# A change to a kernel

A Trainium2 kernel in Tile. Each change is traced through the code before it is run; then its result is given, and at the end why.

## The inputs

The reference program's inputs, by name, type and shape:

~~~text
x: float32 [2, 256, 64, 64]
L0_conv_gn_gamma: float32 [256]
L0_conv_gn_beta: float32 [256]
L0_conv_w_qkv: float32 [768, 256]
L0_conv_w_proj: float32 [256, 256]
L0_conv_b_proj: float32 [256]
L1_conv_W: float32 [256, 4]
L1_conv_b: float32 [256]
L2_conv_w1: float32 [64, 256]
L2_conv_bn1_g: float32 [64]
L2_conv_bn1_b: float32 [64]
L2_conv_bn1_m: float32 [64]
L2_conv_bn1_v: float32 [64]
L2_conv_woff: float32 [27, 64, 3, 3]
L2_conv_boff: float32 [27]
L2_conv_w2: float32 [64, 64, 3, 3]
L2_conv_dcn_b: float32 [64]
L2_conv_bn2_g: float32 [64]
L2_conv_bn2_b: float32 [64]
L2_conv_bn2_m: float32 [64]
L2_conv_bn2_v: float32 [64]
L2_conv_w3: float32 [256, 64]
L2_conv_bn3_g: float32 [256]
L2_conv_bn3_b: float32 [256]
L2_conv_bn3_m: float32 [256]
L2_conv_bn3_v: float32 [256]
L3_conv_gn1_g: float32 [256]
L3_conv_gn1_b: float32 [256]
L3_conv_dw1: float32 [256, 1, 7, 7]
L3_conv_pw1: float32 [18, 256, 1, 1]
L3_conv_pwb1: float32 [18]
L3_conv_w1: float32 [256, 256, 3, 3]
L3_conv_b1: float32 [256]
L3_conv_gn2_g: float32 [256]
L3_conv_gn2_b: float32 [256]
L3_conv_dw2: float32 [256, 1, 7, 7]
L3_conv_pw2: float32 [18, 256, 1, 1]
L3_conv_pwb2: float32 [18]
L3_conv_w2: float32 [256, 256, 3, 3]
L3_conv_b2: float32 [256]
~~~

## The kernel

This version passes the check below. Parts that the changes do not touch are left out, as marked.

~~~python
import heapq
import itertools
from collections import deque
from contextlib import ExitStack
import concourse.bass as bass
import concourse.tile as tile
from concourse import mybir
from concourse.bass_utils import run_bass_kernel_spmd
from concourse.masks import make_identity
F32 = mybir.dt.float32
BF16 = mybir.dt.bfloat16
I32 = mybir.dt.int32
AF = mybir.ActivationFunctionType
ALU = mybir.AluOpType
AX = mybir.AxisListType
PSUM = bass.MemoryType.PSUM
DRAM = bass.MemoryType.DRAM
P = 128
B, C, H, W = 2, 256, 64, 64
HW = H * W
NB = HW // 512
CM = 64
# ... lines 23 to 29 stand in the diff
V_DCNB, V_BOFF, V_PWB = 22, 23, 24
V_GN_G, V_GN_B, V_CB = (26, 32), (28, 34), (30, 36)
V_COLS = 38
class Bank:
    def __init__(self, pool, put_off=False):
        self.pool, self.put_off, self.late = pool, put_off, deque()
    def __call__(self, shape):
        self.flush()
        return self.pool.tile(shape, F32, name="pm")
    def later(self, f):
        if self.put_off:
            self.late.append(f)
        else:
            f()
    def flush(self):
        while self.late:
            self.late.popleft()()
class Net:
    def __init__(self, ctx, tc, a, out):
        self.tc, self.nc, self.a, self.out = tc, tc.nc, a, out
        nc = self.nc
        const = ctx.enter_context(tc.tile_pool(name="const", bufs=1))
        self.small = ctx.enter_context(tc.tile_pool(name="small", bufs=2))
        dram = ctx.enter_context(tc.tile_pool(name="dram", bufs=1, space=DRAM))
# ... lines 54 to 59 left out
        self.later = [(self.sel, a["sel"]), (self.shift, a["shift"])]
        self.img2, self.img3, self.x2d = [], [], []
        self.xn_d, self.xa_d = [], []
        for b in range(B):
            self.img2.append(dram.tile([GH * GW, 2 * CM], F32, name=f"img2_{b}"))
            self.img3.append(dram.tile([GH * GW, 2 * C], F32, name=f"img3_{b}"))
            self.x2d.append(dram.tile([C, HW], F32, name=f"x2d_{b}"))
            self.xn_d.append(dram.tile([C, HW], F32, name=f"xn_{b}"))
            self.xa_d.append(dram.tile([C, HW], F32, name=f"xa_{b}"))
        self.pos_d = dram.tile([C, HW], F32, name="pos_d")
        self.samp_d = [dram.tile([4 * K2 * P, 4 * C], F32, name=f"samp_d{i}") for i in range(EARLY)]
        self.sample = lambda: False
        self.early = {}
# ... lines 73 to 109 left out
    def norm_stats(self):
        return self.small.tile([P, 2, NB, self.nc.vector.BN_STATS_DIM], F32, name="gn_stats")
# ... lines 112 to 142 left out
    def attention(self, bott):
        tc, nc, a = self.tc, self.nc, self.a
        with ExitStack() as ctx:
            wp = ctx.enter_context(tc.tile_pool(name="att_w", bufs=1))
            xp = ctx.enter_context(tc.tile_pool(name="att_x", bufs=4))
            qp = ctx.enter_context(tc.tile_pool(name="att_q", bufs=2))
            kp = ctx.enter_context(tc.tile_pool(name="att_k", bufs=5))
            vp = ctx.enter_context(tc.tile_pool(name="att_v", bufs=6))
            ep = ctx.enter_context(tc.tile_pool(name="att_e", bufs=4))
            etp = ctx.enter_context(tc.tile_pool(name="att_et", bufs=2))
            work = ctx.enter_context(tc.tile_pool(name="att_work", bufs=2))
            one = ctx.enter_context(tc.tile_pool(name="att_one", bufs=1))
            bt = bott.pools(ctx)
            psc = ctx.enter_context(tc.tile_pool(name="att_sc", bufs=2, space=PSUM))
            ptp = ctx.enter_context(tc.tile_pool(name="att_tt", bufs=2, space=PSUM))
            pav = ctx.enter_context(tc.tile_pool(name="att_av", bufs=1, space=PSUM))
            pms = ctx.enter_context(tc.tile_pool(name="att_pm", bufs=1, space=PSUM))
# ... lines 160 to 162 left out
            held = []
            def block(src, i, t=None, pool=xp, name="xb"):
                if t is None:
# ... lines 166 to 169 left out
            rest, pos = (etp.tile([P, 8, 2, 256], F32, name="et") for _ in range(2))
            rest = rest.rearrange("p (i j u) h n -> p i j (u h n)", i=4, j=2)
            pos = pos.rearrange("p m h n -> p (m h n)")[:, : 16 * P].rearrange(
                "p (n c) -> p n c", c=P
            )
            wpos = vp.tile([P, 8, P], F32, name="v").rearrange("p m c -> p (m c)")[:, :C]
            first = []
            for i in range(NB):
                t = xp.tile([P, 2, 512], F32, name="xb") if i < 4 else rest[:, i - 4]
                nc.sync.dma_start(t, rows(a["x"][0])[:, :, 512 * i : 512 * i + 512])
                first.append(t)
                if i == 1:
                    for j in range(2):
                        at = slice(64 * j, 64 * j + 5)
                        nc.sync.dma_start(wpos[at], a["wpos"])
                        nc.sync.dma_start(pos[at], a["pos"][:, :, P * j : P * j + P])
# ... lines 186 to 189 left out
            wproj = one.tile([P, 2, C], F32, name="wproj")
            self.later.append((wproj, a["wproj"]))
# ... lines 192 to 208 left out
            def prepare(b):
                for coef in stats_of(b, (block(a["x"][b], i) for i in range(NB))):
                    yield True
                for i in range(NB):
                    normalize(b, i, coef, block(a["x"][b], i))
                    yield True
            def make_q(u, i, x, dst):
# ... lines 216 to 229 left out
                ps.later(copy)
# ... lines 231 to 256 left out
            def position_term(i):
                pt = psc.tile([P, 2, 512], F32, name="sc")
                for n in range(2):
                    for ob in range(2):
                        at = slice(64 * ob, 64 * ob + 5)
                        nc.tensor.matmul(
                            pt[:, ob, n * C : (n + 1) * C],
                            lhsT=pos[at, 2 * i + n, :],
# ... lines 265 to 268 left out
                t = kp.tile([P, 2, 512], F32, name="k")
                nc.scalar.copy(t, pt)
                nc.sync.dma_start(rows(self.pos_d)[:, :, 512 * i : 512 * i + 512], t)
            def begin():
# ... lines 273 to 276 left out
                zero = one.tile([P, 4, 256], F32, name="f")
# ... lines 278 to 283 left out
                for c in range(4):
# ... lines 285 to 289 left out
                    k[0].append(kp.tile([P, 2, 512], F32, name="k"))
# ... lines 291 to 295 left out
                    v[0].append(vp.tile([P, 8, P], F32, name="v"))
# ... lines 297 to 312 left out
                for t, src in self.later:
# ... lines 314 to 318 left out
            def due(at, f):
                own.setdefault(at, deque()).append(f)
            def plan_unit(u):
                n0 = u * per_unit
                x = {}
                def load(key, i, b):
                    x.setdefault(key, []).append(block(self.xn_d[b], i, *held))
                b = units[u][0]
                for i in range(1, NB):
# ... lines 328 to 337 left out
                def key(c, h):
                    if h == 0:
                        k.setdefault(u + 1, []).append(kp.tile([P, 2, 512], F32, name="k"))
                    pk = ps([P, 512])
                    keys(u + 1, h, x[c], pk)
                    ps.later(lambda: nc.scalar.copy(k[u + 1][c][:, h, :], pk))
                def value(c, j):
                    if j == 0:
                        v.setdefault(u + 1, []).append(vp.tile([P, 8, P], F32, name="v"))
                    pv = ps([P, 512])
                    values(u + 1, x[c][j], pv)
                    ps.later(
# ... lines 350 to 357 left out
            class Block:
                def __init__(self, u, i):
                    self.u, self.i = u, i
                    self.low = work.tile([P, 4, 4], F32, name="low")
                    self.sum = work.tile([P, 4, 4], F32, name="sum")
# ... lines 363 to 374 left out
                def product(self, c, av):
                    if c == 0:
                        self.o = one.tile([P, 4, 256], F32, name="o")
                    nc.vector.tensor_copy(self.o[:, c, :], av)
                def compare(self):
                    low = one.tile([P, 4], F32, name="lowest")
                    nc.vector.tensor_reduce(low, self.low, AX.X, ALU.min)
                    self.w = work.tile([P, 4, 4], F32, name="w")
# ... lines 383 to 387 left out
                def weights(self):
                    w = self.w
                    nc.vector.tensor_mul(self.sum, self.sum, w)
                    total = one.tile([P, 4], F32, name="total")
# ... lines 392 to 400 left out
                def spread(self):
                    pt = ps([P, 512])[:64, :P]
                    nc.tensor.transpose(pt, share, self.ident)
                    t = one.tile([16, P], F32, name="shares")
# ... lines 405 to 407 left out
                    self.f = one.tile([P, 4, 256], F32, name="f")
# ... lines 409 to 413 left out
                def combine(self):
# ... lines 415 to 419 left out
                    if self.i % 2 == 0:
                        Block.avs = one.tile([P, 512], F32, name="avs")
# ... lines 422 to 424 left out
                    if self.i % 2 and units[self.u][1] == 0:
                        nc.gpsimd.tensor_add(self.res, self.res, self.pos)
                def fetch(self):
                    b, hp = units[self.u]
                    i = self.i // 2
                    self.res = block((self.xn_d, self.xa_d)[hp][b], i, pool=one, name="res")
                    if hp == 0:
                        src = rows(Block.pos_d)[:, :, 512 * i : 512 * i + 512]
                        self.pos = one.tile([P, 2, 512], F32, name="pos")
                        nc.sync.dma_start(self.pos, src)
# ... lines 435 to 456 left out
                def second_layer(self):
                    bott.first(units[self.u][0], self.i // 2, self.res, bt, ps)
# ... lines 459 to 493 left out
            def turn(e):
                out = [ptp.tile([P, 8, 64], F32, name="tt") for _ in range(2)]
# ... lines 496 to 515 left out
            def attend(n):
                j, part = divmod(n, 4)
                u, i, c, _, _ = parts(4 * j)
# ... lines 519 to 532 left out
            def first_batch():
                yield from bott.last(0, bt, ps)
                yield from bott.conv(0, bt, ps)
                yield from self.early_image(bott, bt, ps)
            share = one.tile([P, 64], F32, name="share")
            nc.gpsimd.memset(share, 0.0)
            ets, now = {}, {}
            back = []
            def background(count):
                for g in list(back):
                    while count:
                        r = next(g, None)
                        if r is None:
                            back.remove(g)
                            break
                        if not r:
                            break
                        count -= 1
            pts, e = {}, {}
            ready = self.small.tile([P, 4], F32, name="rs_t")[:, :1]
            begin()
            n, more = 0, False
            while n < last + 4 or back or more or any(own.values()):
                u, d = divmod(n, per_unit)
                if d == 0 and u < len(units):
                    plan_unit(u)
                    if u == 0:
                        back.append(prepare(1))
                    if u == 1:
                        back.append(bott.before(0, bt, ps))
                    if u == 2:
# ... lines 564 to 576 stand in the diff
                    keep(n - 1, p, "DVE")
                ps.flush()
                sc = [scores(m) for m in (n + 2, n + 3) if m < last]
                for m in range(len(sc)):
                    lowest(n + 2 + m, sc[m])
                if n < last:
                    p = turn(e.pop(n))
                    keep(n, p, "DVE")
                if sc:
                    e[n + 2] = exponentials(n + 2, sc[0])
                if n < last:
                    keep(n, p, "ACT")
                small(n)
                if 4 <= n < last + 4:
                    attend(n - 4)
                    attend(n - 3)
                small(n + 1)
                if n < last:
                    pts[n + 1] = turn(e.pop(n + 1))
                if sc:
# ... lines 597 to 603 stand in the diff
        nc = self.nc
        p = pool.tile([P, 4, K2, 2], F32, name="pos")
        off = pt[:, :, 0 : 2 * K2].rearrange("p j (k t) -> p j k t", t=2)
        nc.vector.tensor_tensor(p, off, base[:, 4 * i : 4 * i + 4], ALU.add)
        if mask:
            mk = pool.tile([P, 4, K2], F32, name="mask")
            nc.vector.tensor_scalar_max(mk, pt[:, :, 2 * K2 : 3 * K2], -87.0)
        yield False
# ... lines 612 to 623 stand in the diff
        nc.vector.tensor_scalar_min(f, f, float(H - 1))
        if w is None:
            w = pool.tile([P, 2, 4, K2, 2], F32, name="wt")
        nc.vector.tensor_tensor(w[:, 1], p, f, ALU.subtract)
        yield False
        nc.vector.tensor_scalar(w[:, 0], w[:, 1], -1.0, 1.0, ALU.mult, ALU.add)
        at = g.rearrange("p j k t -> p (j k t)")[:, : 4 * K2]
        at = at.rearrange("p (j k) -> p j k", k=K2)
        nc.vector.scalar_tensor_tensor(
            at, f[:, :, :, 0], float(GW), f[:, :, :, 1], ALU.mult, ALU.add
        )
        nc.vector.tensor_scalar_add(idx, at, float(GW + 1))
        yield True
        if mask:
            nc.vector.tensor_scalar_add(mk, mk, 1.0)
            nc.vector.reciprocal(mk, mk)
            yield False
# ... lines 641 to 647 stand in the diff
        T = DWK * DWK
        self.nc.vector.tensor_tensor(
            wf,
            dw[:, cb].unsqueeze(2).to_broadcast([P, T, 2 * K2]),
            pw[:, cb].unsqueeze(1).to_broadcast([P, T, 2 * K2]),
            ALU.mult,
        )
    def offsets(self, i, srcs, wt, bias, base, idx, w4, pool, wide, ps, odp=None, y0=0, later=lambda f: f(), w=None):
        nc, half, size = self.nc, DWK // 2, DWK
        m = size * 2 * K2
        pd = ps([P, 512])
        order = [half] + [t for t in range(size) if t != half]
        n = 0
        for s, src in enumerate(srcs):
            for t in order:
                y = 8 * i + t - half
                r0, r1 = max(0, -y), min(8, H - y)
                nc.tensor.matmul(
                    pd[:m, r0 * W : r1 * W],
                    lhsT=wt(s, t),
                    rhs=src[:, (y + r0 - y0) * W : (y + r1 - y0) * W],
                    start=(n == 0),
                    stop=(n == len(srcs) * size - 1),
                )
                n += 1
                yield "bank"
        later(
            lambda: nc.scalar.copy(
                wide[:m, :, half : half + W], pd[:m].rearrange("p (r w) -> p r w", w=W)
# ... lines 677 to 680 left out
        sums = pz.rearrange("p (r w) -> p r w", w=W)
        for t in range(size):
            g = t % 4
            nc.tensor.matmul(
                sums[32 * g : 32 * g + 32],
                lhsT=self.shift[:m, t, :],
                rhs=wide[:m, :, t : t + W],
                start=(t < 4),
                stop=(t + 4 >= size),
            )
        yield "bank"
        od = odp() if odp else pool.tile([P, 512], F32, name="od")
        later(lambda: nc.scalar.activation(od, pz, AF.Identity, bias=bias))
        yield
        pt = ps([P, 4, 32])
        for j in range(4):
            nc.tensor.matmul(
                pt[:, j, :], lhsT=od[:, j * P : (j + 1) * P], rhs=self.sel, start=True, stop=True
            )
        yield "bank"
        for _ in self.corners(i, pt, False, base, idx, w4, pool, w):
            yield
    def gather(self, dst, img, idx):
        self.nc.gpsimd.indirect_dma_start(
            out=dst,
            out_offset=None,
            in_=img,
            in_offset=bass.IndirectOffsetOnAxis(ap=idx, axis=0),
# ... lines 709 to 715 stand in the diff
            wp = ctx.enter_context(tc.tile_pool(name="bt_w", bufs=1))
            self.corner = ctx.enter_context(tc.tile_pool(name="bt_c", bufs=self.CORNERS))
            self.idx, self.w4 = {}, {}
            self.kept = {
                n: ctx.enter_context(tc.tile_pool(name=f"bt_{n}", bufs=bufs))
                for n, bufs in (("h", 3), ("work", 1))
            }
            self.lock = False
            self.h, self.blocks, self.done = {}, [0] * B, set()
            self.w1 = wp.tile([P, 2, CM], F32, name="w1")
            self.woff = wp.tile([CM, K2, 32], F32, name="woff")
            self.w2 = wp.tile([P, 5, CM], F32, name="w2")
            self.w3 = wp.tile([CM, C], F32, name="w3")
            self.gmask = wp.tile([P, P], F32, name="gmask3")
            self.base = wp.tile([P, HW // P, K2, 2], F32, name="base")
            net.later += [
                (self.w1, a["bw1"]),
                (self.woff, a["woff"]),
                (self.w2[:, 0:4, :], a["bw2"][0:512].rearrange("(c p) o -> p c o", p=P)),
                (self.w2[0:64, 4, :], a["bw2"][512:576]),
                (self.w3, a["bw3"]),
                (self.gmask, a["gmask"][:, 1, :]),
                (self.base, a["base"]),
            ]
            self.stats = {}
            self.boff = wp.tile([P, 1], F32, name="boff")
            nc.vector.memset(self.boff, 0.0)
# ... lines 743 to 749 stand in the diff
                n: ctx.enter_context(tc.tile_pool(name=f"bt_{n}", bufs=bufs))
                for n, bufs in (("g", gathers), ("s", sums), ("t", 6), ("x", 2))
            }
        def block(self, pool, src, i):
            t = pool.tile([P, 2, 512], F32, name="bx")
            self.net.nc.sync.dma_start(
                t, src.rearrange("(cb p) n -> p cb n", p=P)[:, :, 512 * i : 512 * i + 512]
            )
            return t
        def first(self, b, i, x, pools, ps):
            net, nc, h = self.net, self.net.nc, self.h
            s, t = net.bn_s, net.bn_t
            def rows(i):
                if (b, i) not in h:
                    h[b, i] = pools["h"].tile([CM, 10 * W], F32, name="h")
                return h[b, i]
            pc = ps([P, 256])
            for cb in range(2):
                for j in range(2):
                    nc.tensor.matmul(
                        pc[CM * j : CM * j + CM],
                        lhsT=self.w1[:, cb, :],
                        rhs=x[:, cb, 256 * j : 256 * j + 256],
# ... lines 773 to 776 left out
            if i > 0:
                where.append((rows(i - 1), 9, 0, 1))
            if i < NB - 1:
                where.append((rows(i + 1), 0, 7, 1))
# ... lines 781 to 788 left out
            ps.later(copy)
            self.blocks[b] = i + 1
        def before(self, b, pools, ps):
            net, nc = self.net, self.net.nc
            work, h = pools["work"], self.h
            img = net.img2[b].rearrange("(y x) (s c) -> y x s c", x=GW, c=CM)
            def image(i):
# ... lines 796 to 800 left out
                t = work.tile([P, 4, CM], F32, name="imgt")
                nc.vector.tensor_copy(t, pt)
                for r in range(2):
                    for s in range(2):
                        y0 = 8 * i + r + 1 - s
                        dst = img[y0 : y0 + 7 : 2, 1 : W + 1, s, :].rearrange("j x c -> x j c")
                        queue = nc.scalar if b == 1 and i == NB - 1 and s else nc.sync
                        queue.dma_start(dst, t[64 * r : 64 * r + 64, :, :])
            for i in range(NB):
# ... lines 810 to 814 left out
                if 0 < i < NB - 1:
                    yield from self.offsets(b, i - 1, pools, ps)
            self.done.add(b)
        def last(self, b, pools, ps):
            while b not in self.done:
                yield False
            for i in (NB - 2, NB - 1):
                yield from self.offsets(b, i, pools, ps)
        def offsets(self, b, i, pools, ps):
            net, nc, h, work = self.net, self.net.nc, self.h, pools["work"]
# ... lines 825 to 848 left out
            ps.later(lambda: copy((0, 1)))
            yield "any"
            for _ in range((1, 6)[b] if i < NB - 2 else 1):
                yield False
            while self.lock or len(self.idx) == self.CORNERS:
# ... lines 854 to 861 left out
            idx = self.idx[b, i] = self.corner.tile([P, 4, K2], I32, name="bidx")
            w4 = self.w4[b, i] = self.corner.tile([P, 4, K2, 4], F32, name="bw4")
            for _ in net.corners(i, pt, True, self.base, idx, w4, work):
                yield "any"
            self.lock = False
        def conv(self, b, pools, ps):
# ... lines 868 to 870 left out
            for i in range(NB):
                for g in range(5):
                    for j in range(4) if g < 4 else (0, 2):
                        steps.append((i, g, (j,) if g < 4 else (j, j + 1)))
            fours = {}
            def gather(n):
                if n < len(steps):
                    i, g, js = steps[n]
                    fours[n] = pools["g"].tile([P, 2, 4, CM], F32, name="bfour")
                    for m, (j, k) in enumerate((j, k) for j in js for k in self.GROUPS[g]):
                        net.gather(fours[n][:, m].rearrange("p s c -> p (s c)"), net.img2[b], self.idx[b, i][:, j, k : k + 1])
            def weigh(n):
                i, g, js = steps[n]
                four, ks = fours.pop(n), self.GROUPS[g]
                w = self.w4[b, i]
# ... lines 886 to 890 left out
            def add(n, four, sampled):
                i, g, js = steps[n]
                engine = (nc.gpsimd, nc.vector)[b]
                sm = pools["s"].tile([P, 2, CM], F32, name="bsmp")
                engine.tensor_add(four[:, :, 0:2, :], four[:, :, 0:2, :], four[:, :, 2:4, :])
                engine.tensor_add(sm, four[:, :, 0, :], four[:, :, 1, :])
                if g < 4:
                    sampled.append(sm.rearrange("p n f -> p (n f)"))
                else:
                    sampled.extend(sm[:, m, :] for m in range(2))
            def transpose(g, sampled):
# ... lines 902 to 905 left out
                st = pools["t"].tile([P, 512], F32, name="bst")
                ps.later(lambda: nc.scalar.copy(st[:n], pt[:n]))
                return st
            def second(sts):
# ... lines 910 to 920 left out
                h2 = pools["t"].tile([P, 512], F32, name="bst")[:CM]
# ... lines 922 to 928 left out
                ps.later(copy)
# ... lines 930 to 950 left out
            def later(n, f):
                heapq.heappush(todo, (n, next(order), f))
            for n, (i, g, js) in enumerate(steps):
                gather(n + ahead)
                if g == 0 and js == (0,):
                    x = self.block(pools["x"], net.xa_d[b], i)
# ... lines 957 to 965 left out
                later(n + 2, lambda g=g, sm=sampled, sts=sts: sts.append(transpose(g, sm)))
                sampled = []
                if g == 4:
                    del self.idx[b, i]
                    later(n + 3, lambda sts=sts, h2=h2: h2.append(second(sts)))
                    for ob in range(2):
# ... lines 972 to 976 left out
                        later(
                            n + 5 + 2 * ob, lambda i=i, ob=ob, x=x, h2=h2: third(i, ob, h2[0], x)
                        )
                        later(n + 6 + 2 * ob, out)
# ... lines 981 to 983 left out
    def early_image(self, bott, pools, ps):
        nc, x2d = self.nc, self.x2d[0]
        sc, sh = self.norm_scale(bott.stats[0], bott.gmask, V_GN_G[0], V_GN_B[0], ps)
        yield True
        v = self.img3[0].rearrange("(y x) (s c) -> y x s c", x=GW, c=C)
        ahead = bott.block(pools["x"], x2d, 0)
        for i in range(NB):
            x = ahead
            if i < NB - 1:
                ahead = bott.block(pools["x"], x2d, i + 1)
            for cb in range(2):
                nc.scalar.activation(
                    x[:, cb, :], x[:, cb, :], AF.Relu,
                    scale=sc[:, cb : cb + 1], bias=sh[:, cb : cb + 1],
                )
            dst = self.xn_d[0].rearrange("(cb p) n -> p cb n", p=P)
            nc.sync.dma_start(dst[:, :, 512 * i : 512 * i + 512], x)
            yield True
            for g in range(2):
                pt = ps([P, 2, C])
                for j in range(2):
                    px = (2 * g + j) * P
                    for cb in range(2):
                        nc.tensor.transpose(
                            pt[:, j, cb * P : cb * P + P], x[:, cb, px : px + P], self.ident
                        )
                t = pools["g"].tile([P, 2, 4, CM], F32, name="bfour")
                t = t.rearrange("p j s c -> p j (s c)")
                nc.vector.tensor_copy(t, pt)
                for r in range(2):
                    for s in range(2):
                        y0 = 8 * i + 4 * g + r + 1 - s
# ... lines 1016 to 1022 stand in the diff
        src = self.xn_d[0].rearrange("(cb p) n -> p cb n", p=P)
        def rows(i):
            return max(0, 8 * i - half), min(H, 8 * i + 8 + half)
        def load(i):
            y0, y1 = rows(i)
            for cb in range(2):
                nc.sync.dma_start(xs[cb][:, : (y1 - y0) * W], src[:, cb, y0 * W : y1 * W])
        xbs = [xp.tile([P, 2, 512], F32, name="xb") for _ in range(4)]
        held.append(xbs.pop())
        t = pools["t"].tile([P, 512], F32, name="bst")
        dw = t[:, : 2 * T].rearrange("p (c t) -> p c t", c=2)
        pw = t[:, 2 * T : 2 * T + 4 * K2].rearrange("p (c o) -> p c o", c=2)
        nc.sync.dma_start(dw, a["dw"][0])
        nc.sync.dma_start(pw, a["pw"][0])
        load(0)
        border = kp.tile([P, 2, 512], F32, name="k").rearrange("p u n -> p (u n)")
        wide = border[:, : 8 * (W + DWK - 1)].rearrange("p (r w) -> p r w", w=W + DWK - 1)
        nc.gpsimd.memset(wide, 0.0)
        yield True
        wf, whole = [], xs + [border]
        for cb in range(2):
            t = pools["x"].tile([P, 2, 512], F32, name="bx").rearrange("p u n -> p (u n)")
            whole.append(t)
# ... lines 1046 to 1055 stand in the diff
            if gathers:
                dst, idx = gathers.popleft()
                four = free.popleft()
                self.gather(four, self.img3[0], idx)
                stores.append((dst, four))
            return gathers or stores
# ... lines 1062 to 1077 stand in the diff
                if done == "bank":
                    continue
                while bott.lock and not mine:
                    yield False
                bott.lock = mine = True
                yield True
            bott.lock = False
            if i + 1 < EARLY:
                load(i + 1)
            if i + 1 == EARLY:
                free.extend(whole)
            for m in range(4 * K2):
                k, j = divmod(m, 4)
                gathers.append((self.samp_d[i][m * P : m * P + P, :], idx[:, j, k : k + 1]))
    def deform(self, bott):
        tc, nc, a = self.tc, self.nc, self.a
        with ExitStack() as ctx:
            gp = ctx.enter_context(tc.tile_pool(name="df_g", bufs=10))
# ... lines 1096 to 1102 stand in the diff
            ptp = ctx.enter_context(tc.tile_pool(name="df_pt", bufs=2, space=PSUM))
            pop = ctx.enter_context(tc.tile_pool(name="df_po", bufs=1, space=PSUM))
            T = DWK * DWK
            ps = Bank(pmisc)
            def pd(shape):
                return pdw.tile(shape, F32, name="pd")
            x, stats = {}, dict(bott.stats)
            def load(b, src, pool):
                x[b] = pool.tile([P, 2, HW], F32, name=f"x{b}")
                src = src.rearrange("(cb p) n -> p cb n", p=P)
                for i in range(4):
                    cols = slice(1024 * i, 1024 * i + 1024)
                    queue = (nc.gpsimd, nc.sync)[b]
                    queue.dma_start(x[b][:, :, cols], src[:, :, cols])
            base = bott.base
            def offset_weights(l):
                queue = (nc.gpsimd, nc.sync)[l]
                dw = wp.tile([P, 2, T], F32, name="dw")
                queue.dma_start(dw, a["dw"][l])
                pw = wp.tile([P, 2, 2 * K2], F32, name="pw")
                queue.dma_start(pw, a["pw"][l])
                yield
                yield
                self.wf = wp.tile([P, 2, T, 2 * K2], F32, name="wf")
# ... lines 1127 to 1135 left out
            def image(b, l):
                if l == 0:
                    load(b, self.x2d[b], ctx.enter_context(tc.tile_pool(name="df_x1", bufs=1)))
                sc, sh = yield from self.norm_steps(
                    stats[b], bott.gmask, V_GN_G[l], V_GN_B[l], ps
# ... lines 1141 to 1143 left out
                for i in range(NB):
# ... lines 1145 to 1147 left out
                            xs, xs, AF.Relu, scale=sc[:, cb : cb + 1], bias=sh[:, cb : cb + 1]
                        )
                        yield
                    t = work.tile([P, 4, C], F32, name="imgt")
                    for g in range(2):
                        pt = ps([P, 2, C])
                        for j in range(2):
                            px = (4 * i + g * 2 + j) * P
                            for cb in range(2):
                                nc.tensor.transpose(
                                    pt[:, j, cb * P : cb * P + P],
                                    x[b][:, cb, px : px + P],
                                    self.ident,
                                )
                        yield
                        nc.vector.tensor_copy(t[:, g * 2 : g * 2 + 2, :], pt)
                        if g == 1:
                            for r in range(2):
                                for s in range(2):
                                    y0 = 8 * i + r + 1 - s
                                    dst = v[y0 : y0 + 7 : 2, 1 : W + 1, s, :]
                                    nc.sync.dma_start(
                                        dst.rearrange("j x c -> x j c"),
                                        t[64 * r : 64 * r + 64, :, :],
# ... lines 1172 to 1185 stand in the diff
                        i,
                        [x[b][:, cb, :] for cb in range(2)],
                        lambda s, row: wf[:, s, DWK * row : DWK * row + DWK, :].rearrange(
                            "p t o -> p (t o)"
                        ),
                        self.vec[:, V_PWB + l : V_PWB + l + 1],
                        base, idx, w4, work, ods[i % 2], pd, w=w,
                    )
            ods = [wp.tile([P, 8, W + DWK - 1], F32, name=f"wide{n}") for n in range(2)]
            for t in ods:
                nc.gpsimd.memset(t, 0.0)
            layers = [(b, l) for l in range(2) for b in range(B)]
            BLOCK = 4 * K2
            LAYER, ALL = NB * BLOCK, len(layers) * NB * BLOCK
            AHEAD, LEAD = 8, BLOCK + 16
            due = {}
            fours, smps, pts, sts, outs, ress = {}, {}, {}, {}, {}, {}
            def parts(s):
                n, r = divmod(s, LAYER)
                i, r = divmod(r, BLOCK)
                return n, i, r // 4, r % 4
            def gather(s):
                if s < ALL:
                    n, i, k, j = parts(s)
                    b, l = layers[n]
                    fours[s] = gp.tile([P, 4, C], F32, name="four")
                    four = fours[s].rearrange("p s c -> p (s c)")
                    if n == 0 and i < EARLY:
                        queue = nc.gpsimd if s < AHEAD else nc.sync
                        m = 4 * k + j
                        queue.dma_start(four, self.samp_d[i][m * P : m * P + P, :])
                        return
                    idx = corners[b, l, i][0]
                    self.gather(four, self.img3[b], idx[:, j, k : k + 1])
            def weight(s, c):
                n, i, k, j = parts(s)
                w4 = corners[(*layers[n], i)][1]
# ... lines 1223 to 1229 stand in the diff
                return w[:, side, j, k, axis : axis + 1]
            def left(s):
                if paired(s):
                    uv = fours[s][:, 0:2].rearrange("p s c -> p (s c)")
                    nc.scalar.mul(uv, uv, share(s, 0, 1))
            def right(s):
                if paired(s):
                    four = fours[s].rearrange("p s c -> p (s c)")
                    uv = four[:, : 2 * C]
                    nc.vector.scalar_tensor_tensor(
                        uv, four[:, 2 * C :], share(s, 1, 1), uv, ALU.mult, ALU.add
                    )
            def first(s):
                if s < ALL:
                    smps[s] = sp.tile([P, C], F32, name="smp")
                    scale = share(s, 0, 0) if paired(s) else weight(s, 0)
                    nc.scalar.mul(smps[s], fours[s][:, 0], scale)
            def others(s):
                if paired(s):
                    nc.vector.scalar_tensor_tensor(
                        smps[s], fours.pop(s)[:, 1], share(s, 1, 0), smps[s], ALU.mult, ALU.add
                    )
                elif s < ALL:
                    four = fours.pop(s)
# ... lines 1254 to 1257 left out
            def turn(s):
                if 0 <= s < ALL:
# ... lines 1260 to 1269 left out
            def evacuate(u):
                if 0 <= 4 * u < ALL:
                    sts[u] = tp.tile([P, 2, 512], F32, name="st")
                    nc.scalar.copy(sts[u], pts.pop(u))
            def product(u, q, s):
                if not 0 <= 4 * u < ALL:
                    return
                n, i, k, _ = parts(4 * u)
# ... lines 1278 to 1280 left out
                nc.tensor.matmul(
# ... lines 1282 to 1285 left out
                    stop=(k == K2 - 1 and c == 1),
                )
                if q == 3:
                    del sts[u]
                    if n == 1 and i == NB - 1:
                        conv_weight(1, k)
                if k == K2 - 1 and c == 1:
                    finish(n, i, ob, s)
            def finish(n, i, ob, s):
# ... lines 1295 to 1299 left out
                if l == 0:
# ... lines 1301 to 1303 left out
                    due.setdefault(s + 1, []).append(first_layer)
                    due.setdefault(s + 3, []).append(
                        lambda: nc.vector.bn_stats(stats[b][:, ob, i, :], xs)
                    )
                else:
                    res = places["res"].tile([P, 512], F32, name="res")
                    nc.sync.dma_start(res, self.x2d[b][rows, cols])
                    def second_layer():
                        nc.vector.scalar_tensor_tensor(res, out, bias, res, ALU.add, ALU.add)
                        nc.sync.dma_start(self.out[b, rows, cols], res)
                    due.setdefault(s + 2, []).append(second_layer)
            class Side:
                def __init__(self, start, rate, steps, more=lambda s: 0):
                    self.start, self.rate, self.steps, self.count = start, rate, steps, 0
                    self.more = more
                def follow(self, s):
                    while self.steps and self.count < self.rate * (s - self.start) + self.more(s):
                        self.count += 1
                        try:
                            next(self.steps)
                        except StopIteration:
                            self.steps = None
            OFFS = 24
            inner, places = ExitStack(), {}
            second = bott.conv(1, bott.pools(inner, 8, 7), ps)
            for s in range(AHEAD):
                gather(s)
                conv_weight(0, s)
            conv_weight(0, AHEAD)
            begun = offsets(0, 0)
# ... lines 1334 to 1342 stand in the diff
                n = s // LAYER
                if s == LAYER:
                    stats[1] = self.norm_stats()
                gather(s + AHEAD)
                left(s + 3)
                right(s + 2)
                first(s + 1)
                others(s)
                if (s - 7) % 4 == 0:
                    evacuate((s - 7) // 4)
                product(*divmod(s - 9, 4), s)
                turn(s - 3)
                for f in due.pop(s, ()):
                    f()
                last.follow(s)
                if seconds:
                    seconds.follow(s)
                    if not seconds.steps:
                        seconds = None
                        stats[1] = bott.stats[1]
                        inner.close()
                        places["res"] = ctx.enter_context(tc.tile_pool(name="df_r", bufs=2))
                        images.append(Side(s, 0.9, image(*layers[1])))
                if s % LAYER == LAYER // 2 and 1 <= n < len(layers) - 1:
                    images.append(
                        Side(s, IMAGE / (LAYER // 2 - LEAD - 12), image(*layers[n + 1]))
                    )
                if s % LAYER == LAYER - LEAD - 8 and n + 1 < len(layers):
                    for o in images + offs:
                        for _ in o.steps or ():
                            pass
                    images, offs = [], []
                    offs.append(Side(s, OFFS / BLOCK, offsets(*layers[n + 1])))
                for o in images + offs:
                    o.follow(s)
    def run(self):
        with ExitStack() as ctx:
            bott = self.Bottleneck(ctx, self)
            engines = mybir.EngineType
            ctx.enter_context(
# ... lines 1383 to 1386 left out
            self.attention(bott)
            self.deform(bott)
def _layout(i):
# ... lines 1390 to 1397 left out
    for s in ("v", "g", "m", "b"):
        vec += [f"L2_conv_bn{n}_{s}" for n in (1, 2, 3)]
# ... lines 1400 to 1410 left out
    arrays = {
# ... lines 1412 to 1417 left out
        "woff": padded(i["L2_conv_woff"].reshape(27, CM, K2).transpose(1, 2, 0)),
# ... lines 1419 to 1421 left out
        "pw": np.stack(
            [blocks(i[f"L3_conv_pw{n}"].reshape(2 * K2, C).T) for n in (1, 2)]
# ... lines 1424 to 1426 left out
    one = np.arange(P)
    arrays["gmask"] = np.stack(
        [(one[:, None] // n == one[None, :] // n) / np.float32(n) for n in (32, 8)], 1
    ).astype(np.float32)
    row = one[:, None, None] - 2 * K2 * np.arange(DWK)[None, :, None]
    arrays["shift"] = ((row == np.arange(32)) & (row < 2 * K2)).astype(np.float32)
    arrays["sel"] = (one[:, None] % 32 == np.arange(32)[None, :]).astype(np.float32)
    tap = np.arange(K2)
    pixel = np.arange(HW // P)[None, :] * P + one[:, None]
    arrays["base"] = np.stack(
# ... lines 1437 to 1446 left out
    arrays["pos"] = np.stack([jj, ii, ones - jj, ones - ii, ones], 0)
    return {f"in_{n}": np.ascontiguousarray(v) for n, v in arrays.items()}
def kernel(**inputs):
    import numpy as np
    import concourse.bacc as bacc
    arrays = _layout({n: np.asarray(v) for n, v in inputs.items()})
    nc = bacc.Bacc("TRN2", target_bir_lowering=False, num_devices=1)
    aps = {
        n[3:]: nc.dram_tensor(n, v.shape, mybir.dt.from_np(v.dtype), kind="ExternalInput").ap()
        for n, v in arrays.items()
# ... lines 1457 to 1462 left out
~~~

## The check

Each version is built for the chip and then run in the instruction-level simulator with its race detector on. The run must end, and the outputs must be finite and agree with the reference within bounds. A version can fail by a data race, a semaphore race, a deadlock, NaN or inf, wrong values, a read of memory that it has not written, or a refusal by the build. The simulator fills memory that was never written with NaN and refuses most reads of bytes that still belong to an earlier tile. Tile gives a tile its slot at its first write; tiles of one tag take their slots in the order in which the code first writes them, while other ready work may be reordered; a deadlock over slots is found when the kernel is built.

## Change 1, to the kernel above

~~~diff
--- before.py
+++ after.py
@@ -23,7 +23,7 @@
 K2 = 9
 EPS = 1e-5
 DWK = 7
-EARLY = 2
+EARLY = 4
 GH, GW = H + 1, W + 2
 (V_GN0_G, V_GN0_B, V_BPROJ) = (0, 2, 4)
 V_BNV, V_BNG, V_BNM, V_BNB = 6, 10, 14, 18
@@ -564,13 +564,13 @@
                         back.append(first_batch())
                     if u == 3:
                         back.insert(0, bott.before(1, bt, ps))
-                        back.append(self.early_samples(bott, bt, held, xp, vp, kp, ps))
+                        back.append(self.early_samples(bott, bt, held, xp, vp, kp, one, ps))
                 def small(at):
                     steps = own.pop(at, ())
                     for f in steps:
                         f()
                     if not steps and u > 1:
-                        background(1)
+                        background(1 + (n % 4 == 0))
                 if n - 1 in pts:
                     p = pts.pop(n - 1)
                     keep(n - 1, p, "ACT")
@@ -597,7 +597,7 @@
                     e[n + 3] = exponentials(n + 3, sc[1])
                 if u or n % 8 == 0:
                     background(1)
-                for _ in range(1 + (n % 16 in (10, 12, 14))):
+                for _ in range(1 + (n % 16 in (2, 6, 10, 12, 14))):
                     more = self.sample()
                 n += 2
     def corners(self, i, pt, mask, base, idx, w4, pool, w=None):
@@ -612,12 +612,12 @@
         if mask:
             nc.scalar.activation(mk, mk, AF.Exp, scale=-1.0)
         nc.vector.tensor_scalar(p, p, float(H), -1.0, ALU.min, ALU.max)
-        whole = pool.tile([P, 4, K2, 2], I32, name="whole")
+        whole = pool.tile([P, 4, K2, 2], F32, name="whole").bitcast(I32)
         nc.vector.tensor_copy(whole, p)
         yield True
         f = pool.tile([P, 4, K2, 2], F32, name="floor")
         nc.vector.tensor_copy(f, whole)
-        g = pool.tile([P, 4, K2, 2], F32, name="above")
+        g = whole.bitcast(F32)
         nc.vector.tensor_tensor(g, f, p, ALU.is_gt)
         yield False
         nc.vector.tensor_tensor(f, f, g, ALU.subtract)
@@ -641,7 +641,7 @@
             for s in range(2):
                 nc.vector.tensor_mul(w[:, s, :, :, 1], w[:, s, :, :, 1], mk)
             yield False
-        for s in range(4):
+        for s in range(4 if w4 is not None else 0):
             nc.vector.tensor_mul(w4[:, :, :, s], w[:, s % 2, :, :, 0], w[:, s // 2, :, :, 1])
         yield True
     def filters(self, wf, cb, dw, pw):
@@ -709,7 +709,7 @@
         )
     class Bottleneck:
         GROUPS = [(0, 1), (2, 3), (4, 5), (6, 7), (8,)]
-        CORNERS = NB + EARLY + 1
+        CORNERS = NB + EARLY
         def __init__(self, ctx, net):
             self.net = net
             nc, a, tc = net.nc, net.a, net.tc
@@ -743,7 +743,7 @@
             nc.vector.tensor_copy(self.boff[32:64], net.vec[0:32, V_BOFF : V_BOFF + 1])
             self.od = wp.tile([P, 512], F32, name="bod")
             nc.gpsimd.memset(self.od, 0.0)
-        def pools(self, ctx, gathers=5, sums=8):
+        def pools(self, ctx, gathers=5, sums=7):
             self.ahead = gathers - 1
             tc = self.net.tc
             return self.kept | {
@@ -1016,7 +1016,7 @@
                         dst = v[y0 : y0 + 3 : 2, 1 : W + 1, s, :].rearrange("j x c -> x j c")
                         nc.sync.dma_start(dst, t[64 * r : 64 * r + 64])
                 yield True
-    def early_samples(self, bott, pools, held, xp, vp, kp, ps):
+    def early_samples(self, bott, pools, held, xp, vp, kp, one, ps):
         nc, a = self.nc, self.a
         T, half = DWK * DWK, DWK // 2
         xs = [vp.tile([P, 8, P], F32, name="v").rearrange("p m c -> p (m c)") for _ in range(2)]
@@ -1046,10 +1046,11 @@
             wf.append(t[:, : T * 2 * K2].rearrange("p (t o) -> p t o", o=2 * K2))
             self.filters(wf[cb], cb, dw, pw)
             yield True
+        xbs.append(one.tile([P, 2, 512], F32, name="pos"))
         free = deque(x.rearrange("p u n -> p (u n)") for x in xbs)
         gathers, stores = deque(), deque()
         def gather():
-            if len(stores) > 1 and len(free) < 3 or not gathers and stores:
+            if len(stores) > 1 and len(free) < 4 or not gathers and stores:
                 dst, four = stores.popleft()
                 nc.sync.dma_start(dst, four)
                 free.append(four)
@@ -1062,16 +1063,17 @@
         self.sample = gather
         for i in range(EARLY):
             idx = bott.corner.tile([P, 4, K2], I32, name="bidx")
-            w4 = self.early[i] = bott.corner.tile([P, 4, K2, 4], F32, name="bw4")
+            w = bott.corner.tile([P, 4, K2, 4], F32, name="bw4").rearrange("p a k c -> p (a k c)")
+            w = self.early[i] = w.rearrange("p (s j k t) -> p s j k t", s=2, j=4, t=2)
             steps = self.offsets(
                 i, xs,
                 lambda s, row: wf[s][:, DWK * row : DWK * row + DWK, :].rearrange(
                     "p t o -> p (t o)"
                 ),
                 self.vec[:, V_PWB : V_PWB + 1],
-                bott.base, idx, w4, pools["work"], wide, ps,
+                bott.base, idx, None, pools["work"], wide, ps,
                 odp=lambda: pools["t"].tile([P, 512], F32, name="bst"), y0=rows(i)[0],
-                later=ps.later,
+                later=ps.later, w=w,
             )
             mine = False
             for done in steps:
@@ -1096,7 +1098,7 @@
             wp = ctx.enter_context(tc.tile_pool(name="df_w", bufs=1))
             work = ctx.enter_context(tc.tile_pool(name="df_work", bufs=2))
             cp = ctx.enter_context(tc.tile_pool(name="df_c", bufs=4))
-            sp = ctx.enter_context(tc.tile_pool(name="df_s", bufs=8))
+            sp = ctx.enter_context(tc.tile_pool(name="df_s", bufs=5))
             tp = ctx.enter_context(tc.tile_pool(name="df_t", bufs=2))
             pmisc = ctx.enter_context(tc.tile_pool(name="df_pm", bufs=1, space=PSUM))
             pdw = ctx.enter_context(tc.tile_pool(name="df_pd", bufs=1, space=PSUM))
@@ -1172,14 +1174,14 @@
                                     )
                         yield
             IMAGE = 4 + 6 * NB + 1
-            corners = {(0, 0, i): (None, w4, None) for i, w4 in self.early.items()}
+            corners = {(0, 0, i): (None, None, w) for i, w in self.early.items()}
             def offsets(b, l):
                 if b == 0:
                     yield from offset_weights(l)
                 wf = self.wf
                 for i in range(EARLY if (b, l) == (0, 0) else 0, NB):
                     idx = cp.tile([P, 4, K2], I32, name="didx")
-                    w4 = cp.tile([P, 4, K2, 4], F32, name="dw4")
+                    w4 = cp.tile([P, 4, K2, 4], F32, name="dw4") if b or l else None
                     w = cp.tile([P, 2, 4, K2, 2], F32, name="dwt")
                     corners[b, l, i] = idx, w4, w
                     yield from self.offsets(
@@ -1223,7 +1225,7 @@
                 return w4[:, j, k, c : c + 1]
             def paired(s):
                 n, i, _, j = parts(s)
-                return s < ALL and (i >= EARLY if n == 0 else j % 2 == 1)
+                return s < ALL and (n == 0 or j % 2 == 1)
             def share(s, side, axis):
                 n, i, k, j = parts(s)
                 w = corners[(*layers[n], i)][2]
@@ -1334,9 +1336,13 @@
             next(begun)
             load(0, self.xn_d[0], wp)
             offs = [Side(EARLY * BLOCK - LEAD - 6, OFFS / BLOCK, begun)]
+            for s in range(3):
+                left(s)
+            for s in range(2):
+                right(s)
             first(0)
             last = Side(0, 1, bott.last(1, bott.kept, ps))
-            seconds = Side(0, 0.9, second, lambda s: 2.5 * min(s, EARLY * BLOCK))
+            seconds = Side(0, 0.9, second, lambda s: 1.1 * min(s, EARLY * BLOCK))
             stats[0] = self.norm_stats()
             images = []
             for s in range(ALL + 16):
~~~

### Trace

**Step 1. The diff, hunk by hunk.**
- `EARLY` 2 to 4: `samp_d`, `CORNERS`, `offs` start, `early` loops.
- The call adds `one`; `background(1 + (n % 4 == 0))` and two more `sample()` slots change the pace.
- `corners`: `whole` becomes an F32 tile seen as I32, and `g` aliases it; tag "above" goes. `w4` may be None.
- `CORNERS = NB + EARLY` is 12 (was 11); `sums` 8 to 7.
- `early_samples`: a fourth buffer, tag "pos" of `one`; threshold 4; `w` is kept in a "bw4" tile and `w4` is None.
- `deform`: `df_s` 8 to 5; `corners` entries hold `w`; "dw4" exists only for `b or l`; `paired` holds for all of n == 0; initial `left`/`right`; a new `seconds` rate.

**Step 2. Aliased `g`.** `whole` is written by `tensor_copy(whole, p)` and read by `tensor_copy(f, whole)`. Then `tensor_tensor(g, f, p, is_gt)` overwrites the same 288 bytes with floats. Is the integer value still wanted? The printed uses after it are `f - g` and `at = g.rearrange(...)`, and both want floats. All these are Vector instructions on one tile. The Trainium skill's Vector engine page warns that the drain does not make a same-engine read-after-write safe; Tile's tracking by tile supplies the waits, since both views are of one tile. Element size is 4 both ways, so alignment holds.

**Step 3. The `w` view.** The "bw4" tile has 4·9·4 = 144 elements. "p (s j k t)" with s=2, j=4, t=2 leaves k=9: 2·4·9·2 = 144. `w[:, 1]` is [P,4,9,2], the shape of `p` and `f`. `if w is None` is skipped, so both halves are written straight into the kept tile. With `w4` None, `range(0)` writes nothing, and `mask` is False here.

**Step 4. Who reads a None `w4`?** `weight` reads entry [1]. `first` calls it only when not `paired(s)`, and `others` takes its unpaired branch likewise. For n == 0 `paired` is always true, for i = 0..3 (entry [2] is the early `w`) and for i = 4..7 (`dwt`). For n ≥ 1 the layers are (1,0), (0,1), (1,1), all with `b or l` true, so "dw4" exists. `share` indexes `w[:, side, j, k, axis]`, matching the layout in step 3.

**Step 5. The pipeline's start.** At loop s the calls are `left(s+3)`, `right(s+2)`, `first(s+1)`, `others(s)`. At s=0 these touch 3, 2, 1, 0. Items 0, 1, 2 need `left`, items 0, 1 need `right`, item 0 needs `first`; the added loops give exactly those, after `gather` made fours 0..7. No item is scaled twice. At s=140, `left(143)` is early and `left(144)` at s=141 uses block 4's `dwt`, whose gather was issued at s=136.

**Step 6. Is block 4's corner ready at s=136?** `offs` starts at 144 − 52 − 6 = 86, rate 24/36; by s=136 it has taken about 33 steps. Formerly the start was 14 and the need at s=64: the same 50 steps of s. By s=228 about 95 steps are taken for four blocks, and the drain loop completes the rest. Only four `didx`/`dwt` tiles are used in layer 0, which fits `bufs=4`.

**Step 7. `smp` with 5 slots.** At loop s `first(s+1)` writes a new tile before `turn(s-3)` is issued. Live: s−3, s−2, s−1, s, s+1, which is five. The slot of s−4 was freed by `turn(s-4)` in loop s−1. Exactly enough, if `turn(s)` reads tile s in its own call; its body is left out, and the calls printed agree with this.

**Step 8. `bsmp` with 7.** `conv(1)` already ran with `bott.pools(inner, 8, 7)`, and the add-to-transpose distance (`later(n + 2, ...)`) does not depend on `b` or `ahead`. The engine differs, and transposes are issued in the same order. A circular wait would need a transpose issued later than it was there.

**Step 9. Corner slots.** Can 12 be exceeded? `early_samples` opens only when `first_batch` no longer consumes the count. It first loads `xn_d[0]`, written by `early_image`, after `conv(0)`. By then batch 0's eight `bidx`/`bw4` have had their last readers issued. Remaining: 8 of batch 1 plus 4 early = 12. During `conv(0)` the guard `len(self.idx) == self.CORNERS` keeps batches 0 and 1 at 12 or fewer. It closes with no slot spare.

Could `early_samples` slip in while `first_batch` yields False? `last(0)` does yield False, but it precedes `conv(0)`, begun a whole unit earlier; `conv`'s yields are left out.

**Step 10. The "pos" tile of `one`, one slot.** Its other user is `fetch` with hp == 0. `bott.before(0)` is started in unit 1, `bott.before(1)` and `early_samples` in unit 3, so units run (0,0), (0,1), (1,0), (1,1), and unit 3 never fetches pos. The last read is the `gpsimd.tensor_add` of unit 2's last block, a few turns into unit 3. The first write of the new tile is a `gather` after 144 conv steps, 24 or so image steps and the first `offsets`. Even at the new pace this lies well past that read, by estimate.

**Step 11. `free`.** Four buffers: after two gathers free=2, stores=2. Then each call stores one (free 3) and gathers (free 2). After `whole` adds five, it settles at free 3, stores 6. `popleft` never meets an empty deque, and each buffer has 1024 elements, the row of `img3`. `free.extend(whole)` still comes only after the last block's offsets, whose reads of `xs`, `wf` and `wide` Tile orders before the overwriting gathers. `load(i)` for i ≤ 3 fills at most 14·64 = 896 of 1024 columns.

**Step 12. `seconds`.** At s=228 it has 205 + 158 = 363 steps against 385 before. If `conv(1)` needed more, image (1,0) would come late. Its yields are left out; 144 steps plus a tail leave room at two yields each.

**Step 13. Space.** Attention: +144 (160 padded) + 576 − 512 − 288 = about −64 bytes. Deform: +736 − 3072 − further "above" tiles, smaller.

**Step 14. Weighing.** No fault is followed to an end. The tightest places are the slot counts of 5 and 12, and the riskiest new access is the gather into the "pos" slot, closed by unit 3 having hp == 1 in `fetch`. The forecast is a pass, with the remaining risk in a deadlock over slots.

Verdict before the run: it passes the check (chance of passing: 80 in 100).

### Result

The version passed the check. It also gave the right result on a Trainium2 chip.

## Why change 1 passed

A near version was refused by the build:

~~~text
ValueError: Not enough space for pool "bt_x" with 8 kb per partition, max_allocated=0 in MemoryType.SB. There was 7.5 kb per partition left
  Pool allocated at kernel.py:750
  line 1461, in kernel: with tile.TileContext(nc) as tc, ExitStack() as ctx:
~~~

From that version to this one:

~~~diff
--- before.py
+++ after.py
@@ -710,5 +710,5 @@
     class Bottleneck:
         GROUPS = [(0, 1), (2, 3), (4, 5), (6, 7), (8,)]
-        CORNERS = NB + EARLY + 1
+        CORNERS = NB + EARLY
         def __init__(self, ctx, net):
             self.net = net
@@ -1337,4 +1337,8 @@
             load(0, self.xn_d[0], wp)
             offs = [Side(EARLY * BLOCK - LEAD - 6, OFFS / BLOCK, begun)]
+            for s in range(3):
+                left(s)
+            for s in range(2):
+                right(s)
             first(0)
             last = Side(0, 1, bott.last(1, bott.kept, ps))
~~~

The build was closest to failing on attention's SBUF space. The near version is refused at "bt_x", which holds two "bx" tiles of 4 KiB, with 7.5 kb left for 8 kb. Of its two differing hunks only `CORNERS` sizes a pool; the missing `left`/`right` calls allocate nothing. `NB + EARLY + 1` gives 13 corner slots with `EARLY = 4`. Each slot holds a "bidx" of 144 bytes, 160 after padding to 32, and a "bw4" of 576, so 736 in all. `CORNERS = NB + EARLY` drops one slot. The space left becomes about 7.5 + 0.7 = 8.2 kb, and "bt_x" fits.

Against the earlier passing kernel's 11 slots, this version adds 736 bytes and removes 512 ("bsmp", `sums` 8 to 7) and 288 ("above"), a net 64 saved. With 13 slots the net is 672 more. The message does not say which call of `bott.pools` was refused. In `deform` even 13 slots add 1472 bytes against 3072 freed in "df_s", so attention is the place that grew. The rule, that pools must fit in what is left of a partition, comes from the message.

Twelve slots still suffice if batch 0's eight are released first: eight of batch 1 plus four early ones.

The near version also lacks the prologue. Items 0 to 2 would miss `left`, and items 0 and 1 `right`, although `paired` now holds for them; wrong values are likely there, not run.

The trace in hindsight. The forecast was right. Step 13 decided the build: its "about −64 bytes" recounts as 160 + 576 − 512 − 288, and the near version's 7.5 kb shows how thin the margin was, which the step could not know. Step 5 closed the missing prologue correctly, and step 9's 8 + 4 = 12 fits the slots. One remark in step 11 is false: 1024 elements is the row of `samp_d` (4 * C), while a row of `img3` has 2 * C = 512, so each gather takes two rows' worth. The buffers still have the right size. Step 7 rested on the left-out body of `turn`, step 9 on the left-out yields of `conv`, step 10 on an inferred order of `units` and an estimate of pace, and step 12 on unseen yields. The pass settles for this schedule that five "smp" slots, twelve corner slots and the "pos" slot do not deadlock, and that `conv(1)` finishes in time for correct values.

To carry over. When a constant that sizes a long-lived pool is raised, add up the padded bytes per slot against what the same change frees in every pool open at once. When a pipelined path is extended to item 0, check that its prologue runs every stage the first loop trip skips.
